# A change to a kernel

A Trainium2 kernel in raw Bass. Each change is traced through the code before it is run; then its result is given, and at the end why.

## The inputs

From the reference program:

~~~python
kernel_name = 'mk_adj_preln_d2_adj_r2_9b021c'
_drawn_inputs = setup_inputs
def setup_inputs(seed: int=0):
    np.random.seed(seed)
    _w = jnp.asarray
    def _rec_inputs():
        import jax
        import jax.numpy as jnp
        _gk = jax.random.key(seed)
        x = -0.0005207 + 1.001 * jax.random.normal(jax.random.fold_in(_gk, 1), (8192, 128), jnp.float32)
        _a = jax.random.bernoulli(jax.random.fold_in(_gk, 2), 0.00195312, (8192, 8192))
        _a = jnp.logical_or(_a, jnp.swapaxes(_a, -1, -2))
        _a = jnp.logical_or(_a, jnp.eye(8192, dtype=bool))
        adj = _a.astype(jnp.int32)
        return (x, adj)
    x, adj = _rec_inputs()
    def _L0_gnn_setup():
        import jax, jax.numpy as jnp
        import numpy as np
        N = 4096
        F_IN = 128
        F_OUT = 128
        ALPHA = 0.2
        NEG_BIG = -9000000000000000.0
        key = jax.random.key(seed)
        k1, k2, k3, k4 = jax.random.split(key, 4)
        h = jax.random.normal(k1, (N, F_IN), dtype=jnp.float32)
        adj = jax.random.randint(k2, (N, N), 0, 2, dtype=jnp.int32)
        W = jax.random.normal(k3, (F_IN, F_OUT), dtype=jnp.float32) * (1.414 / np.sqrt(F_IN))
        a = jax.random.normal(k4, (2 * F_OUT, 1), dtype=jnp.float32) * (1.414 / np.sqrt(2 * F_OUT))
        return {'h': h, 'adj': adj, 'W': W, 'a': a}
    _L0_gnn_all = _L0_gnn_setup()
    _L0_gnn_in = {k: v for k, v in _L0_gnn_all.items() if k in ('W', 'a')}
    del _L0_gnn_all
    def _L1_gnn_setup():
        import jax, jax.numpy as jnp
        import numpy as np
        N, D, H = (4096, 128, 128)
        KEEP_RATIO = 0.5
        TEMP = 1.0
        COS_EPS = 0.0001
        NEG = -9000000000000000.0
        def _cos_normalize(x):
            n = jnp.linalg.norm(x, axis=-1, keepdims=True)
            return x / jnp.maximum(n, COS_EPS)
        key = jax.random.key(seed)
        k1, k2, k3, k4 = jax.random.split(key, 4)
        features = jax.random.normal(k1, (N, D), dtype=jnp.float32)
        adj = jax.random.randint(k2, (N, N), 0, 2, dtype=jnp.int32)
        Wq = jax.random.normal(k3, (H, D), dtype=jnp.float32) * 0.001
        Wk = jax.random.normal(k4, (H, D), dtype=jnp.float32) * 0.001
        return {'features': features, 'adj': adj, 'Wq': Wq, 'Wk': Wk}
    _L1_gnn_all = _L1_gnn_setup()
    _L1_gnn_in = {k: v for k, v in _L1_gnn_all.items() if k in ('Wq', 'Wk')}
    del _L1_gnn_all
    return {'x': x, 'adj': adj, 'L0_gnn_W': _L0_gnn_in['W'], 'L0_gnn_a': _L0_gnn_in['a'], 'L1_gnn_Wq': _L1_gnn_in['Wq'], 'L1_gnn_Wk': _L1_gnn_in['Wk']}
def setup_inputs(seed=0):
    import zlib
    import numpy as np
    out = dict(_drawn_inputs(seed))
    spreads = {}
    factors = {}
    for name, (base, spread) in spreads.items():
        noise = np.random.default_rng([zlib.crc32(name.encode()), seed]).standard_normal(out[name].shape)
        drawn = base * np.exp(spread * noise) if base else spread * noise
        out[name] = jnp.asarray(drawn.astype(out[name].dtype))
    for name, factor in factors.items():
        out[name] = (out[name] * factor).astype(out[name].dtype)
    return out
~~~

## The kernel

This version passes the check below. Parts that the changes do not touch are left out, as marked.

~~~python
import numpy as np
import concourse.bass as bass
from concourse import mybir
from contextlib import ExitStack
F32, F16, I32 = mybir.dt.float32, mybir.dt.float16, mybir.dt.int32
ALU = mybir.AluOpType
ACT = mybir.ActivationFunctionType
AX = mybir.AxisListType
N, D, P = 8192, 128, 128
T = N // P
IW = 512
NI = N // IW
NJ = T // 2
STEP = 2048
RING = 4
RING0 = 8
LAG = 3
C0 = 1024
NC0 = N // C0
IT0 = C0 // P
U0 = T // (STEP // C0)
G0 = U0 // RING0
IT1 = IW // P
G1 = T // (STEP // IW) // RING
VW = D + 2
UW = 2 * D + 2
TG = T // 4
X_GROUPS = (0, 2, 4, 8, 12, TG)
LEAD = 7
EPS = 1e-5
ALPHA = 0.2
LIFT = 10.0
LIFT_V = 4.0
BELOW = 1.0 - 2.0 ** -11
EMPTY = 2.0 ** -110
COS_EPS = 1e-4
ZT = 4
ZR = 4
TINY = 1e-30
LIFT_H = 64.0
W_TOP = 4096.0
EARLY = 4
X1_EARLY = (0, 4, 7)
X1_LATE = (1, 5, 2, 6, 3)
FOLDS = (0, 16, 48, T)
LN = ("diff", "total", "m2", "dsq", "between", "var", "rstd", "nbias")
EPI0 = ("den", "elu", "x1", "stats") + LN + ("lo",)
EPI1 = ("some", "max", "recip", "scale", "keep", "kept", "lows", "y")
def graph_layers(nc, x, adj, w, wt, a, wqk, wkq, out):
    ctx = ExitStack()
    with ctx:
        def sb(name, shape, dt=F32):
            return ctx.enter_context(nc.sbuf_tensor(name, shape, dt))
        def sem(name):
            return ctx.enter_context(nc.semaphore(name))
        a_rows = nc.dram_tensor("a_rows", [T, P], F32, kind="Internal").ap()
        x1_dram = nc.dram_tensor("x1_dram", [P, N], F32, kind="Internal").ap()
        k_rows = nc.dram_tensor("k_rows", [T, P], F32, kind="Internal").ap()
        ident = sb("ident", [P, P])
# ... lines 60 to 64 left out
        empty_w = sb("empty_w", [P, P])
        v_sum = sb("v_sum", [P, D + 1])
# ... lines 67 to 78 left out
        den = sb("den", [P, 4, IT0])
# ... lines 80 to 89 left out
        v2 = v_buf[:, :].bitcast(F16)
# ... lines 91 to 94 left out
        z_buf = scratch[:, 0:C0]
# ... lines 96 to 102 left out
        k_row_sb = scratch[0:FOLDS[1], 14 * IW:14 * IW + P]
# ... lines 104 to 121 left out
        bank = ctx.enter_context(nc.psum_tensor("bank", [P, 8, 512], F32))
# ... lines 123 to 150 left out
        s_adj = [sem(f"adj_in{k}") for k in range(RING0)]
        s_sg = sem("mask_ready")
        s_p = sem("weights_ready")
        s_used = sem("weights_used")
        s_free = sem("layer0_sums_read")
        s_pre = sem("sums_preset")
        s_ev = sem("epilogue0_vector")
        s_neg = sem("negative_part_ready")
        s_uh = sem("h_high_ready")
        s_ea = sem("epilogue0_scalar")
        s_x1w = [sem(f"x1_written{p}") for p in range(NC0 // 2)]
        s_eh = sem("residual_h_ready")
        s_wkq = sem("wkq_in")
        s_m0 = sem("query_key_product_ready")
        s_wsum = sem("weight_sizes_summed")
# ... lines 166 to 176 left out
        s_rr = sem("key_factor_rows_copied")
# ... lines 178 to 190 left out
        s_ofree = sem("layer1_sums_read")
        s_fv = sem("epilogue1_vector")
        s_fin = sem("residual_in")
        s_out = sem("out_written")
        block = ctx.enter_context(nc.Block())
        def acc0(par, it):
            b, k = 3 * par + it // 3, it % 3
            return bank[:, b, k * (D + 1):(k + 1) * (D + 1)]
        def acc0_group(par, b):
            n = min(3, IT0 - 3 * b)
            return bank[:, 3 * par + b, 0:n * (D + 1)].rearrange("p (n c) -> p n c", n=n)
        def ht_bank(g):
            return bank[:, 6 + g % 2, :].bitcast(F16)
        def qk_pair(g):
            return 0 if g < EARLY else 2 * ((g - EARLY) % 2)
        def qk_banks(g):
            b = qk_pair(g)
            return bank[:, b:b + 2, :].rearrange("p b n -> p (b n)")
        def key_bank(i):
            return bank[:, 4 if i == 0 else 6 if i == 1 else 4 + 2 * ((i - 1) % 2), :]
        def both(g):
            return q_buf[:, :, bass.ds(g * IW, IW)]
        def acc1(par, it):
            return bank[:, 4 + 2 * par + it // 2, (it % 2) * UW:(it % 2) * UW + D + 1]
        def acc1_wide(par, it):
            return bank[:, 4 + 2 * par + it // 2, 0:UW]
        def slot(k, dt=F32):
            return ring[:, k, :].bitcast(dt) if dt != F32 else ring[:, k, :]
        def words0(k):
            return slot(k).rearrange("p (b j n) -> p b j n", b=2, j=2)
        def weights0(k, part):
            return slot(k, F16).rearrange("p (b j n s) -> p b j n s", b=2, j=2, s=2)[:, :, :, :, 1 - part]
        def chunks0(chunk):
            for c in range(NC0):
                chunk(c, c % 2)
        def chunks1(chunk):
            for i in range(NI):
                chunk(i, i % 2)
# ... lines 229 to 231 left out
            def load_x(i):
                q = slice(X_GROUPS[i] * IW, X_GROUPS[i + 1] * IW)
                sp.dma_start(xs[:, q], x[:, q]).then_inc(s_x[i], 16)
# ... lines 235 to 244 left out
            def load0(c, j, k):
                sp.dma_start(slot(k, I32).rearrange("p (b j n) -> p b j n", b=2, j=1),
                             adj_lanes[:, bass.ds(2 * c, 2), bass.ds(j, 1), :]).then_inc(s_adj[k], 16)
            def load1(i, j, k):
                sp.dma_start(adj_ring[:, k, :].rearrange("p (b j n) -> p b j n", b=1, j=2),
                             adj_lanes[:, bass.ds(i, 1), bass.ds(2 * j, 2), :]).then_inc(s_adj[k], 16)
# ... lines 251 to 256 left out
            def load_r(c, par):
                row = a_flat[bass.ds(c * C0, C0)].rearrange("(o n) -> o n", o=1)
                sp.dma_start(r_ring[:, par, :], row.to_broadcast([P, C0])).then_inc(s_rin[par], 16)
# ... lines 260 to 263 left out
                def group(g):
                    for k in range(RING0):
                        sp.wait_ge(s_used, U0 * c + RING0 * (g - 1) + k + 1)
                        load0(c, RING0 * g + k, k)
# ... lines 268 to 292 left out
                def group(g):
                    for k in range(RING):
                        sp.wait_ge(s_m, RING * (G1 * i + g - 1) + k + 1)
                        load1(i, RING * g + k, k)
# ... lines 297 to 337 left out
        def _(act):
            act.wait_ge(s_wa, 1)
            nc.scalar.activation(w_ext[:, D:VW], bank[:, 7, 0:2], ACT.Copy).then_inc(s_wa_sb, 1)
            def copy_h1t(g, start=False):
                act.wait_ge(s_h1t, g + 1)
                if not start:
                    act.wait_ge(s_wh, g - 1)
                nc.scalar.activation(ht_ring[:, g % 2, :], bank[:, g % 2, :], ACT.Relu,
                                     accum_out=h_sums[:, g:g + 1]).then_inc(s_h1c, 1)
            def evac1(g):
                act.wait_ge(s_wh, g + 1)
                for b in range(2):
                    src = bank[:, 2 + 2 * (g % 2) + b, 0:2 * VW].rearrange("p (n c) -> p n c", n=2)
                    ins = nc.scalar.activation(v0[:, 4 * g + 2 * b:4 * g + 2 * b + 2, :], src, ACT.Copy)
                ins.then_inc(s_whc, 1)
            def root1(q):
                act.wait_ge(s_stat, len(LN) * q + LN.index("var") + 1)
                nc.scalar.activation(small[:, 4, 16 * q:16 * q + 16], small[:, 3, 16 * q:16 * q + 16],
                                     ACT.Sqrt).then_inc(s_sd, 1)
# ... lines 357 to 368 left out
            def mask0(c, u):
                k = u % RING0
                act.wait_ge(s_adj[k], 16 * (G0 * c + u // RING0 + 1))
                act.nop(nofuse=True)
                nc.scalar.activation(slot(k), slot(k, I32), ACT.Sign).then_inc(s_sg, 1)
            mask0(0, 0)
            act.wait_ge(s_vsum, 1)
            nc.scalar.activation(v_sum[:, 0:D], bank[:, 6, 0:D], ACT.Copy).then_inc(s_vsum, 1)
            act.wait_ge(s_at, 1)
            act.wait_ge(s_ab, 13)
            nc.scalar.activation(at_sb, bank[0:T, 7, 0:P], ACT.Exp, bias=shift[0:T, 1:2]).then_inc(s_atc, 1)
            nc.scalar.activation(th_col[:, :], th_col[:, :], ACT.Exp, bias=shift[:, 1:2]).then_inc(s_exp0, 1)
            act.wait_ge(s_ab, 16)
            nc.scalar.activation(f_col[:, :], f_col[:, :], ACT.Exp, bias=shift[:, 4:5]).then_inc(s_exp0, 1)
            def value_high(q):
                act.wait_ge(s_vz, q + 1)
                nc.scalar.activation(v2_tiles[:, ZT * q:ZT * q + ZT, 0:D + 1], vz_ring[:, q % ZR, :, :],
                                     ACT.Copy).then_inc(s_vh, 1)
            def sizes():
                act.wait_ge(s_w, 64)
                nc.scalar.activation(w_tmp[:, 0:2 * D], wqk_sb[:, :], ACT.Abs, accum_out=w_scale[:, 0:1]).then_inc(s_wsum, 1)
                act.wait_ge(s_m0, 1)
                nc.scalar.activation(m_sb[:, :], bank[:, 7, 0:D], ACT.Copy).then_inc(s_wk, 1)
                nc.scalar.activation(w_tmp[:, 2 * D:3 * D], bank[:, 7, 0:D], ACT.Abs, accum_out=w_scale[:, 1:2]).then_inc(s_wsum, 1)
            def preset(par):
                for i in range(3):
                    g = acc0_group(par, i)
                    ins = nc.scalar.activation(g, v_sum[:, :].unsqueeze(1).to_broadcast([P, g.shape[1], D + 1]),
                                               ACT.Copy, scale=EMPTY)
                ins.then_inc(s_pre, 1)
            def epilogue(c, par):
                at = lambda step: len(EPI0) * c + EPI0.index(step) + 1
                def quotient():
                    act.wait_ge(s_ev, at("den"))
                    for it in range(IT0):
                        ins = nc.scalar.activation(z_buf[:, it * P:(it + 1) * P], acc0(par, it)[:, 0:D], ACT.Copy,
                                                   scale=den[:, 0, it:it + 1])
                    ins.then_inc(s_free, 1)
                    if not (isinstance(c, int) and c == NC0 - 1):
                        act.wait_ge(s_free, c + 1)
                        act.nop(nofuse=True)
                        preset(par)
                def exponential():
                    act.wait_ge(s_free, c + 1)
                    nc.scalar.activation(e_buf, z_buf, ACT.Relu, scale=-1.0).then_inc(s_neg, 1)
                    act.wait_ge(s_neg, c + 1)
                    nc.scalar.activation(e_buf, e_buf, ACT.Exp, scale=-1.0).then_inc(s_ea, 1)
                def root():
                    if c in X1_EARLY:
                        act.wait_ge(s_ev, at("x1"))
                        act.dma_start(x1_dram[:, bass.ds(c * C0, C0)], xs[:, bass.ds(c * C0, C0)]).then_inc(
                            s_x1w[c % (NC0 // 2)], 16)
                    act.wait_ge(s_ev, at("var"))
                    nc.scalar.activation(small[:, 4, 0:IT0], small[:, 3, 0:IT0], ACT.Sqrt,
                                         scale=1.0 / (LIFT_H * LIFT_H)).then_inc(s_ea, 1)
                def normalised(lo=0, hi=IT0):
                    if lo == 0:
                        act.wait_ge(s_ev, at("nbias"))
                    act.nop(nofuse=True)
                    for it in range(lo, hi):
                        ins = nc.scalar.activation(h_buf[:, it * P:(it + 1) * P], xs[:, bass.ds(c * C0 + it * P, P)],
                                                   ACT.Relu, bias=nbias[:, c * IT0 + it:c * IT0 + it + 1],
                                                   scale=rstd[:, c * IT0 + it:c * IT0 + it + 1])
                    if hi < IT0:
                        return
                    ins.then_inc(s_ea, 1)
                    act.wait_ge(s_ea, 3 * c + 3)
                    nc.scalar.activation(u_buf[:, bass.ds(c * IT0, IT0), 0:D], h_buf.rearrange("p (t f) -> p t f", f=D),
                                         ACT.Copy).then_inc(s_uh, 1)
                return quotient, exponential, root, normalised
            def chunk(c, par):
                first = isinstance(c, int) and c == 0
                if first:
                    parts = {2 * (q - ZR) + 2: (lambda q=q: value_high(q)) for q in range(ZR, T // ZT)}
                    parts[25] = lambda: preset(1)
                    value_high(0)
                    value_high(1)
                    mask0(0, 1)
                    for q in range(2, ZR):
                        value_high(q)
                else:
                    parts = dict(zip((5, 9, 13, 17), epilogue(c - 1, 1 - par)))
                    if c == 1:
                        parts[24] = sizes
                for u in range(2 if first else 0, U0):
                    mask0(c, u)
                    if u in parts:
                        parts[u]()
            chunks0(chunk)
            def copy_ht(g):
                act.wait_ge(s_x1w[g // 4], 32)
                act.wait_ge(s_ht, g + 1)
                nc.scalar.activation(both(g), ht_bank(g).rearrange("p (s n) -> p s n", s=2), ACT.Copy).then_inc(s_hc[0], 1)
            def square(g):
                act.wait_ge(s_qk, g + 1)
                if g >= 2:
                    act.wait_ge(s_hs, g - 1)
                nc.scalar.activation(sq_ring[:, g % 2, :], qk_banks(g), ACT.Square).then_inc(s_sq, 1)
            def roots(b):
                act.wait_ge(s_red, FOLDS[b + 1] // 4)
                cols = norms[:, :, FOLDS[b]:FOLDS[b + 1]]
                nc.scalar.activation(cols, cols, ACT.Sqrt).then_inc(s_nr, 1)
            def key_high(i):
                act.wait_ge(s_ks, i + 1)
                nc.scalar.activation(k_buf[:, 0, i * IW:(i + 1) * IW], e_t, ACT.Copy).then_inc(s_hi, 1)
            def load_factors(i):
                act.wait_ge(s_lo, i)
                act.wait_ge(s_rw, 16 if i * IT1 < FOLDS[1] else 32)
                row = k_rows.rearrange("t p -> (t p)")[i * IW:(i + 1) * IW].rearrange("(o n) -> o n", o=1)
                act.dma_start(e_t, row.to_broadcast([P, IW])).then_inc(s_rk, 16)
            quotient, exponential, ln_root, normalised = epilogue(NC0 - 1, 1)
            copy_ht(0)
# ... lines 481 to 512 left out
            def exps(n, k, halves=(0, 1)):
                for hf in halves:
                    act.wait_ge(s_s, 2 * n + hf + 1)
                    for m in range(2):
                        j = 4 * (n % (T // 4)) + 2 * hf + m
                        ins = nc.scalar.activation(p_ring[:, k, (2 * hf + m) * IW:(2 * hf + m + 1) * IW],
                                                   bank[:, 2 * hf + m, :], ACT.Exp, scale=q_scale[:, j:j + 1])
                    ins.then_inc(s_e, 1)
            def high_part(n, k):
                act.wait_ge(s_m, n + 1)
                nc.scalar.activation(hl_buf[:, 0, k, :], p_ring[:, k, :], ACT.Copy).then_inc(s_ph, 1)
            def epilogue1(i, par):
                at = lambda step: len(EPI1) * i + EPI1.index(step) + 1
                def quotient():
                    act.wait_ge(s_fv, at("scale"))
                    act.wait_ge(s_lo, min(i + 3, NI))
                    for it in range(IT1):
                        ins = nc.scalar.activation(e_t[:, it * P:(it + 1) * P], acc1(par, it)[:, 0:D], ACT.Copy,
                                                   scale=den[:, 3, it:it + 1])
                    ins.then_inc(s_ofree, 1)
                def store():
                    act.wait_ge(s_fv, at("y"))
                    act.dma_start(out[:, bass.ds(i * IW, IW)], e_y).then_inc(s_out, 16)
                return quotient, store
            def residual(i):
                act.dma_start(e_x1, x1_dram[:, bass.ds(i * IW, IW)]).then_inc(s_fin, 16)
            def residual_h(i):
                act.wait_ge(s_fin, 16 * (i + 1))
                for it in range(IT1):
                    f, t = slice(it * P, (it + 1) * P), i * IT1 + it
                    ins = nc.scalar.activation(e_h[:, f], e_x1[:, f], ACT.Relu, bias=nbias[:, t:t + 1], scale=rstd[:, t:t + 1])
                ins.then_inc(s_eh, 1)
# ... lines 545 to 574 left out
        def _(dve):
            V = nc.vector
# ... lines 577 to 589 left out
            def scale_bias(lo, hi, at, done, base=0):
                to = slice(base + lo, base + hi)
                V.reciprocal(rstd[:, to], small[:, 4, lo:hi]).then_inc(done, 1)
                dve.wait_ge(done, at("rstd"))
                V.scalar_tensor_tensor(nbias[:, to], small[:, 1, lo:hi], -0.5, rstd[:, to],
                                       ALU.mult, ALU.mult).then_inc(done, 1)
            def norm1(g):
                if g >= 2:
                    dve.wait_ge(s_h1t, g - 1)
                for k in range(3):
                    t = 4 * g + k
                    ins = V.tensor_scalar(h_ring[:, g % 2, k * P:(k + 1) * P], xs[:, t * P:(t + 1) * P],
                                          rstd[:, t:t + 1], nbias[:, t:t + 1], ALU.mult, ALU.add)
                ins.then_inc(s_h1, 1)
            ln_at = lambda q: (lambda step: len(LN) * q + LN.index(step) + 1)
            def statistics(g):
                if g >= TG:
                    return
                if g in X_GROUPS:
                    dve.wait_ge(s_x[X_GROUPS.index(g)], 16)
                for t in range(4 * g, 4 * g + 4):
                    ins = V.bn_stats(stats1[:, t, :], xs[:, t * P:(t + 1) * P])
                ins.then_inc(s_stats, 1)
            def quarter_variance(q):
                dve.wait_ge(s_stats, 4 * (q + 1))
                variance(stats1, 16 * q, 16 * q + 16, ln_at(q), s_stat)
            def quarter_scales(q):
                dve.wait_ge(s_sd, q + 1)
                scale_bias(16 * q, 16 * q + 16, ln_at(q), s_stat)
# ... lines 619 to 656 left out
            dve.wait_ge(s_ab, 11)
            V.tensor_tensor(f_col[:, :], f_col[:, :], v0[:, :, D + 1], ALU.add).then_inc(s_ab, 1)
            dve.wait_ge(s_ab, 12)
            V.scalar_tensor_tensor(shift[:, 3:4], shift[:, 2:3], 0.0, top_b, ALU.max, ALU.add).then_inc(s_ab, 1)
            dve.wait_ge(s_ab, 15)
            V.tensor_scalar(shift[:, 4:5], shift[:, 3:4], -1.0, LIFT_V, ALU.mult, ALU.add).then_inc(s_ab, 1)
            def split_words(word, x, done, first):
                halves = word.bitcast(F16).rearrange("p (n s) -> p n s", s=2)
                V.tensor_scalar(halves[:, :, 1], x, BELOW, None, ALU.mult).then_inc(done, 1)
                dve.wait_ge(done, first)
                V.tensor_tensor(halves[:, :, 0], x, halves[:, :, 1], ALU.subtract).then_inc(done, 1)
            dve.wait_ge(s_atc, 1)
# ... lines 669 to 673 left out
            def value_scaled(q):
                if q >= ZR:
                    dve.wait_ge(s_vl, q - ZR + 1)
                f4 = f_col[:, ZT * q:ZT * q + ZT].unsqueeze(2).to_broadcast([P, ZT, D + 1])
                V.tensor_tensor(vz_ring[:, q % ZR, :, :], v0[:, ZT * q:ZT * q + ZT, 0:D + 1], f4,
                                ALU.mult).then_inc(s_vz, 1)
            def value_low(q):
                dve.wait_ge(s_vh, q + 1)
                tiles = v2_tiles[:, ZT * q:ZT * q + ZT, :]
                V.tensor_tensor(tiles[:, :, VW:VW + D + 1], vz_ring[:, q % ZR, :, :], tiles[:, :, 0:D + 1],
                                ALU.subtract).then_inc(s_vl, 1)
            def epilogue(c, par):
                at = lambda step: len(EPI0) * c + EPI0.index(step) + 1
                def denominators():
                    dve.wait_ge(s_used, U0 * (c + 1))
                    for b in range(3):
                        g = acc0_group(par, b)
                        ins = V.reciprocal(den[:, 0, 3 * b:3 * b + g.shape[1]], g[:, :, D])
                    ins.then_inc(s_ev, 1)
                def residual():
                    dve.wait_ge(s_ea, 3 * c + 1)
                    V.scalar_tensor_tensor(z_buf, z_buf, 0.0, e_buf, ALU.max, ALU.add).then_inc(s_ev, 1)
                    dve.wait_ge(s_ev, at("elu"))
                    x1 = xs[:, bass.ds(c * C0, C0)]
                    V.scalar_tensor_tensor(x1, z_buf, -1.0, x1, ALU.add, ALU.add).then_inc(s_ev, 1)
                def moments():
                    dve.wait_ge(s_ev, at("x1"))
                    dve.nop(nofuse=True)
                    for it in range(IT0):
                        ins = V.bn_stats(stats2[:, it, :], xs[:, bass.ds(c * C0 + it * P, P)])
                    ins.then_inc(s_ev, 1)
                    dve.wait_ge(s_ev, at("stats"))
                    variance(stats2, 0, IT0, at, s_ev)
                def scales():
                    dve.wait_ge(s_ea, 3 * c + 2)
                    scale_bias(0, IT0, at, s_ev, c * IT0)
                def split():
                    dve.wait_ge(s_ea, 3 * c + 3)
                    h8 = h_buf.rearrange("p (t f) -> p t f", f=D)
                    hi = u_buf[:, bass.ds(c * IT0, IT0), 0:D]
                    dve.wait_ge(s_uh, c + 1)
                    V.tensor_tensor(u_buf[:, bass.ds(c * IT0, IT0), D + 2:UW], h8, hi, ALU.subtract).then_inc(s_ev, 1)
                return denominators, residual, moments, scales, split
            def split_weights():
                dve.wait_ge(s_wtop, 1)
                tops, scales = w_scale[:, 2:4], w_scale[:, 4:6]
                V.tensor_scalar(tops, tops, TINY, 1.0 / W_TOP, ALU.max, ALU.mult).then_inc(s_wk, 1)
                dve.wait_ge(s_wk, 2)
                V.reciprocal(scales, tops).then_inc(s_wk, 1)
                dve.wait_ge(s_wk, 3)
                for src, tmp, col in ((wqk_sb, 0, 4), (m_sb, 2 * D, 5)):
                    n = src.shape[1]
                    V.tensor_scalar(w_tmp16[:, 2 * tmp:2 * tmp + n], src[:, :], w_scale[:, col:col + 1], None,
                                    ALU.mult).then_inc(s_wk, 1)
                dve.wait_ge(s_wk, 5)
                for src, tmp, col in ((wqk_sb, 0, 4), (m_sb, 2 * D, 5)):
                    n = src.shape[1]
                    V.scalar_tensor_tensor(w_tmp16[:, 2 * tmp + n:2 * tmp + 2 * n], src[:, :], w_scale[:, col:col + 1],
                                           w_tmp16[:, 2 * tmp:2 * tmp + n], ALU.mult, ALU.subtract).then_inc(s_wk, 1)
                V.tensor_scalar(w_scale[:, 0:1], w_scale[:, 4:5], LIFT_H * COS_EPS, None, ALU.mult).then_inc(s_wk, 1)
                V.tensor_tensor(w_scale[:, 1:2], w_scale[:, 4:5], w_scale[:, 4:5], ALU.mult).then_inc(s_wk, 1)
                dve.wait_ge(s_wk, 9)
                V.tensor_copy(wqk_sb[:, :], w_tmp16[:, 0:4 * D].bitcast(F32)).then_inc(s_wk, 1)
                V.tensor_copy(m_sb[:, :], w_tmp16[:, 4 * D:6 * D].bitcast(F32)).then_inc(s_wk, 1)
                V.tensor_tensor(w_scale[:, 1:2], w_scale[:, 1:2], w_scale[:, 3:4], ALU.mult).then_inc(s_wk, 1)
            def chunk(c, par):
                first = isinstance(c, int) and c == 0
# ... lines 741 to 743 left out
                    value_scaled(0)
                    for q in range(1, ZR):
                        value_scaled(q)
                        value_low(q - 1)
                    value_low(ZR - 1)
                else:
                    parts = dict(zip((3, 10, 11, 15, 19), epilogue(c - 1, 1 - par)))
                    if c == 1:
                        parts[27] = split_weights
                dve.wait_ge(s_rin[par], 8 * c + 16 - 8 * par)
                dve.nop(nofuse=True)
                for u in range(U0):
                    k = u % RING0
# ... lines 757 to 767 left out
            def copy_ht(g):
                dve.wait_ge(s_x1w[g // 4], 32)
                dve.wait_ge(s_ht, g + 1)
                V.tensor_copy(both(g), ht_bank(g).rearrange("p (s n) -> p s n", s=2)).then_inc(s_hc[1], 1)
            def norm_sums(g):
                dve.wait_ge(s_hs, g + 1)
                V.reduce_sum(norms[:, :, 4 * g:4 * g + 4].rearrange("p s t -> p t s"),
                             half_ring[:, g % 2, :].rearrange("p (t s f) -> p t s f", t=4, s=2), AX.X).then_inc(s_red, 1)
            def factors(b):
                dve.wait_ge(s_nr, b + 1)
                cols = slice(FOLDS[b], FOLDS[b + 1])
                V.tensor_scalar(norms[:, :, cols], norms[:, :, cols], w_scale[:, 0:1], None, ALU.max).then_inc(s_nf, 1)
                dve.wait_ge(s_nf, 3 * b + 1)
                V.reciprocal(k_scale[:, cols], norms[:, 1, cols])
                V.reciprocal(q_scale[:, cols], norms[:, 0, cols]).then_inc(s_nf, 1)
                dve.wait_ge(s_nf, 3 * b + 2)
                V.tensor_scalar(k_scale[:, cols], k_scale[:, cols], w_scale[:, 1:2], None, ALU.mult).then_inc(s_nf, 1)
            def copy_rows(b):
                dve.wait_ge(s_tr, b + 1)
                if b == 0:
                    V.tensor_copy(k_row_sb, bank[0:FOLDS[1], 2, 0:P]).then_inc(s_rr, 1)
                else:
                    V.tensor_copy(k_rows_sb, bank[0:T, 7, 0:P]).then_inc(s_rr, 1)
            def key_scaled(i):
                dve.wait_ge(s_kt, i + 1)
                dve.wait_ge(s_rk, 16 * (i + 1))
                V.tensor_tensor(e_t, key_bank(i), e_t, ALU.mult).then_inc(s_ks, 1)
            def key_low(i):
                dve.wait_ge(s_hi, i + 1)
                V.tensor_tensor(k_buf[:, 1, i * IW:(i + 1) * IW], e_t, k_buf[:, 0, i * IW:(i + 1) * IW],
                                ALU.subtract).then_inc(s_lo, 1)
            denominators, residual, moments, scales, split = epilogue(NC0 - 1, 1)
            copy_ht(1)
            norm_sums(0)
            norm_sums(1)
            copy_ht(3)
            norm_sums(2)
            norm_sums(3)
            copy_ht(5)
            factors(0)
            denominators()
            copy_rows(0)
            copy_ht(7)
            residual()
            norm_sums(4)
            norm_sums(5)
            moments()
            copy_ht(9)
# ... lines 816 to 831 left out
            def mask(n, k, turn):
                dve.wait_ge(s_e, 2 * n + 2)
                dve.wait_ge(s_adj[k], 16 * (SN0 + turn + 1))
                V.scalar_tensor_tensor(p_ring[:, k, :], adj_ring[:, k, :], 0.0, p_ring[:, k, :],
                                       ALU.is_gt, ALU.mult).then_inc(s_m, 1)
            def low_part(n, k):
                dve.wait_ge(s_ph, n + 1)
                V.tensor_tensor(hl_buf[:, 1, k, :], p_ring[:, k, :], hl_buf[:, 0, k, :],
                                ALU.subtract).then_inc(s_pl, 1)
# ... lines 841 to 845 left out
                def factors():
                    dve.wait_ge(s_pv, RING * G1 * (i + 1))
                    V.tensor_scalar(c22(1), s, 0.0, 0.5 / LIFT_H, ALU.is_gt, ALU.mult).then_inc(s_fv, 1)
                    V.tensor_scalar(c22(0), s, TINY, None, ALU.max).then_inc(s_fv, 1)
                    dve.wait_ge(s_fv, at("max"))
                    V.reciprocal(c4(2), c4(0)).then_inc(s_fv, 1)
                    dve.wait_ge(s_fv, at("recip"))
                    V.tensor_tensor(c4(3), c4(2), c4(1), ALU.mult).then_inc(s_fv, 1)
                    V.tensor_scalar(c4(0), c4(1), -1.0, 1.0 / LIFT_H, ALU.mult, ALU.add).then_inc(s_fv, 1)
                def kept():
                    dve.wait_ge(s_fv, at("keep"))
                    dve.wait_ge(s_eh, i + 1)
                    if i == 0:
                        dve.wait_ge(s_rw, 32)
                    else:
                        dve.wait_ge(s_out, 16 * i)
                    for it in range(IT1):
                        f = slice(it * P, (it + 1) * P)
                        ins = V.scalar_tensor_tensor(e_y[:, f], e_h[:, f], den[:, 0, it:it + 1], e_x1[:, f],
                                                     ALU.mult, ALU.add)
                    ins.then_inc(s_fv, 1)
                def total():
                    dve.wait_ge(s_fv, at("kept"))
                    dve.wait_ge(s_ofree, i + 1)
                    for it in range(0, IT1, 2):
                        f = slice(it * P, (it + 1) * P)
                        ins = V.scalar_tensor_tensor(e_y[:, f], acc1_wide(par, it)[:, D + 2:UW], den[:, 3, it:it + 1],
                                                     e_y[:, f], ALU.mult, ALU.add)
                    ins.then_inc(s_fv, 1)
                    dve.wait_ge(s_fv, at("lows"))
                    V.tensor_tensor(e_y, e_y, e_t, ALU.add).then_inc(s_fv, 1)
# ... lines 877 to 903 left out
        def _(pe):
# ... lines 905 to 908 left out
            def transpose(dst, src, done):
                for k in range(4):
                    f = slice(k * P, (k + 1) * P)
                    ins = nc.tensor.transpose(dst[:, f], src[:, f], ident[:, :])
                ins.then_inc(done, 1)
            def t1(g, r, start=False):
                pe.wait_ge(s_h1, g + 1)
                pe.wait_ge(s_h1p, g + 1)
                if not start:
                    pe.wait_ge(s_h1c, g - 1)
                transpose(bank[:, r, :], h_ring[:, r, :], s_h1t)
            def project(g, r, start=False):
                pe.wait_ge(s_h1c, g + 1)
                if not start:
                    pe.wait_ge(s_whc, g - 1)
                for k in range(4):
                    ins = mm(bank[:, 2 + 2 * r + k // 2, (k % 2) * VW:(k % 2 + 1) * VW],
                             ht_ring[:, r, k * P:(k + 1) * P], w_ext[:, :], start=True, stop=True)
                ins.then_inc(s_wh, 1)
# ... lines 928 to 941 left out
            mm(bank[:, 6, 0:D], h_sums[:, TG:TG + 1].to_broadcast([P, P]), w_ext[:, 0:D],
               start=True, stop=True).then_inc(s_vsum, 1)
            pe.wait_ge(s_ab, 8)
            nc.tensor.transpose(bank[0:T, 7, 0:P], ab_col[:, 0, :], ident[:, :]).then_inc(s_at, 1)
            pe.wait_ge(s_whc, T // 4)
            pe.wait_ge(s_const, 2)
            parts = ((0, 0), (0, 1), (1, 0))
            def t2(g):
                pe.wait_ge(s_ev, len(EPI0) * (g // 2) + EPI0.index("lo") + 1)
                if g == 0:
                    pe.wait_ge(s_ident, 3)
                if g >= 2:
                    pe.wait_ge(s_hc[g % 2], g // 2)
                for part in range(2):
                    for k in range(4):
                        ins = nc.tensor.transpose(ht_bank(g)[:, part * IW + k * P:part * IW + (k + 1) * P],
                                                  u_buf[:, 4 * g + k, part * (D + 2):part * (D + 2) + D], ident16[:, :])
                ins.then_inc(s_ht, 1)
            def qk(g):
                pe.wait_ge(s_hc[g % 2], g // 2 + 1)
                if g == 0:
                    pe.wait_ge(s_wk, 12)
                    pe.wait_ge(s_free, NC0 - 1)
                elif g <= EARLY:
                    pe.wait_ge(s_sq, g)
                elif g == EARLY + 1:
                    pe.wait_ge(s_rr, 1)
                    pe.wait_ge(s_free, NC0)
                else:
                    pe.wait_ge(s_sq, g - 1)
                for k in range(4):
                    for x, (hs, ws) in enumerate(parts):
                        ins = mm(qk_banks(g)[:, k * 2 * D:(k + 1) * 2 * D],
                                 q_buf[:, hs, g * IW + k * P:g * IW + (k + 1) * P], wqk16[:, ws, :],
                                 start=(x == 0), stop=(x == 2))
                ins.then_inc(s_qk, 1)
            def transpose_factors(b):
                pe.wait_ge(s_nf, 3 * b + 3)
                if b == 0:
                    dst = bank[0:FOLDS[1], 2, 0:P]
                    ins = nc.tensor.transpose(dst, k_scale[:, 0:FOLDS[1]], ident[:, :])
                else:
                    ins = nc.tensor.transpose(bank[0:T, 7, 0:P], k_scale[:, :], ident[:, :])
                ins.then_inc(s_tr, 1)
            def keys(i):
                if i >= 3:
                    pe.wait_ge(s_fv, len(EPI1) * (i - 3) + EPI1.index("lows") + 1)
                elif i == 2:
                    pe.wait_ge(s_ks, 2)
                for x, (hs, ms) in enumerate(parts):
                    ins = mm(key_bank(i), m16[:, ms, :], q_buf[:, hs, i * IW:(i + 1) * IW], start=(x == 0), stop=(x == 2))
                ins.then_inc(s_kt, 1)
            def chunk(c, par):
# ... lines 995 to 998 left out
                def group(g, peeled=False):
                    for k in range(RING0):
                        u = RING0 * g + k
                        if last and u in early:
                            for step, which in early[u]:
                                step(which)
                        if peeled and k == 0 and not first:
                            pe.wait_ge(s_pre, c)
                        if first:
                            pe.wait_ge(s_vl, 4 * g + k // 2 + 1)
                        pe.wait_ge(s_p, U0 * c + u + 1)
                        for jj in range(2):
                            j = 2 * u + jj
                            for it in range(IT0):
                                f = slice((it % 4) * P, (it % 4 + 1) * P)
                                for ps, us in parts:
                                    ins = mm(acc0(par, it), weights0(k, ps)[:, it // 4, jj, f],
                                             v2[:, bass.ds((2 * j + us) * VW, D + 1)],
                                             start=False, stop=False, skip_group_check=True)
                        ins.then_inc(s_used, 1)
                if first:
                    pe.wait_ge(s_vsum, 2)
                    for it in range(IT0):
                        mm(acc0(par, it), empty_w[:, :], v_sum[:, :], start=it % 3 == 0, stop=False, skip_group_check=True)
                group(0, peeled=True)
                if c == 1:
                    pe.wait_ge(s_wkq, 16)
                    mm(bank[:, 7, 0:D], wkq_sb[:, 0:D], wkq_sb[:, D:2 * D], start=True, stop=True).then_inc(s_m0, 1)
                if last:
                    for g in range(1, G0):
                        group(g)
                else:
# ... lines 1031 to 1097 left out
def kernel(x, adj, L0_gnn_W, L0_gnn_a, L1_gnn_Wq, L1_gnn_Wk):
    import concourse.bacc as bacc
    from concourse.bass_utils import run_bass_kernel_spmd
    def lanes(m):
        return np.ascontiguousarray(np.asarray(m).reshape(T, P, D).transpose(1, 0, 2).reshape(P, N))
# ... lines 1103 to 1113 left out
    args = [nc.dram_tensor(n, v.shape, mybir.dt.from_np(v.dtype), kind="ExternalInput").ap() for n, v in arrays.items()]
    args.append(nc.dram_tensor("out", (P, N), F32, kind="ExternalOutput").ap())
# ... lines 1116 to 1120 left out
~~~

## The check

Each version is built for the chip and then run in the instruction-level simulator with its race detector on. The run must end, and the outputs must be finite and agree with the reference within bounds. A version can fail by a data race, a semaphore race, a deadlock, NaN or inf, wrong values, a read of memory that it has not written, or a refusal by the build. The simulator fills memory that was never written with NaN and refuses most reads of bytes that still belong to an earlier tile.

## Change 1, to the kernel above

~~~diff
--- before.py
+++ after.py
@@ -23,6 +23,7 @@
 IT1 = IW // P
 G1 = T // (STEP // IW) // RING
 VW = D + 2
+WIDE = VW + D + 1
 UW = 2 * D + 2
 TG = T // 4
 X_GROUPS = (0, 2, 4, 8, 12, TG)
@@ -44,7 +45,7 @@
 X1_LATE = (1, 5, 2, 6, 3)
 FOLDS = (0, 16, 48, T)
 LN = ("diff", "total", "m2", "dsq", "between", "var", "rstd", "nbias")
-EPI0 = ("den", "elu", "x1", "stats") + LN + ("lo",)
+EPI0 = ("densum", "den", "low", "elu", "x1", "stats") + LN + ("lo",)
 EPI1 = ("some", "max", "recip", "scale", "keep", "kept", "lows", "y")
 def graph_layers(nc, x, adj, w, wt, a, wqk, wkq, out):
     ctx = ExitStack()
@@ -154,6 +155,7 @@
         s_used = sem("weights_used")
         s_free = sem("layer0_sums_read")
         s_pre = sem("sums_preset")
+        s_ds = sem("denominators_summed")
         s_ev = sem("epilogue0_vector")
         s_neg = sem("negative_part_ready")
         s_uh = sem("h_high_ready")
@@ -194,20 +196,21 @@
         s_out = sem("out_written")
         block = ctx.enter_context(nc.Block())
         def acc0(par, it):
-            b, k = 3 * par + it // 3, it % 3
-            return bank[:, b, k * (D + 1):(k + 1) * (D + 1)]
-        def acc0_group(par, b):
-            n = min(3, IT0 - 3 * b)
-            return bank[:, 3 * par + b, 0:n * (D + 1)].rearrange("p (n c) -> p n c", n=n)
+            k = it % 2
+            return bank[:, 4 * par + it // 2, k * WIDE:k * WIDE + D + 1]
+        def acc0_wide(par, it):
+            return bank[:, 4 * par + it // 2, 0:WIDE]
+        def acc0_column(par, col):
+            return bank[:, 4 * par:4 * par + 4, col]
         def ht_bank(g):
-            return bank[:, 6 + g % 2, :].bitcast(F16)
+            return bank[:, 2 + g % 2, :].bitcast(F16)
         def qk_pair(g):
-            return 0 if g < EARLY else 2 * ((g - EARLY) % 2)
+            return 0 if g < EARLY else 4 * ((g - EARLY) % 2)
         def qk_banks(g):
             b = qk_pair(g)
             return bank[:, b:b + 2, :].rearrange("p b n -> p (b n)")
         def key_bank(i):
-            return bank[:, 4 if i == 0 else 6 if i == 1 else 4 + 2 * ((i - 1) % 2), :]
+            return bank[:, 7 if i == 0 else 6 if i == 1 else 4 + 2 * ((i - 1) % 2), :]
         def both(g):
             return q_buf[:, :, bass.ds(g * IW, IW)]
         def acc1(par, it):
@@ -391,9 +394,13 @@
                 nc.scalar.activation(m_sb[:, :], bank[:, 7, 0:D], ACT.Copy).then_inc(s_wk, 1)
                 nc.scalar.activation(w_tmp[:, 2 * D:3 * D], bank[:, 7, 0:D], ACT.Abs, accum_out=w_scale[:, 1:2]).then_inc(s_wsum, 1)
             def preset(par):
-                for i in range(3):
-                    g = acc0_group(par, i)
-                    ins = nc.scalar.activation(g, v_sum[:, :].unsqueeze(1).to_broadcast([P, g.shape[1], D + 1]),
+                sums = bank[:, 4 * par:4 * par + 4, 0:WIDE + D + 1]
+                nc.scalar.activation(sums[:, :, D + 1:WIDE].rearrange("p b (s n) -> p b s n", s=2),
+                                     ident[:, 0:D // 2 + 1].unsqueeze(1).unsqueeze(1).to_broadcast([P, 4, 2, D // 2 + 1]),
+                                     ACT.Copy, scale=0.0)
+                for k in range(2):
+                    ins = nc.scalar.activation(sums[:, :, k * WIDE:k * WIDE + D + 1],
+                                               v_sum[:, :].unsqueeze(1).to_broadcast([P, 4, D + 1]),
                                                ACT.Copy, scale=EMPTY)
                 ins.then_inc(s_pre, 1)
             def epilogue(c, par):
@@ -404,15 +411,13 @@
                         ins = nc.scalar.activation(z_buf[:, it * P:(it + 1) * P], acc0(par, it)[:, 0:D], ACT.Copy,
                                                    scale=den[:, 0, it:it + 1])
                     ins.then_inc(s_free, 1)
-                    if not (isinstance(c, int) and c == NC0 - 1):
-                        act.wait_ge(s_free, c + 1)
-                        act.nop(nofuse=True)
-                        preset(par)
                 def exponential():
-                    act.wait_ge(s_free, c + 1)
+                    act.wait_ge(s_ev, at("low"))
                     nc.scalar.activation(e_buf, z_buf, ACT.Relu, scale=-1.0).then_inc(s_neg, 1)
                     act.wait_ge(s_neg, c + 1)
                     nc.scalar.activation(e_buf, e_buf, ACT.Exp, scale=-1.0).then_inc(s_ea, 1)
+                    if c != NC0 - 1:
+                        preset(par)
                 def root():
                     if c in X1_EARLY:
                         act.wait_ge(s_ev, at("x1"))
@@ -440,7 +445,11 @@
                 first = isinstance(c, int) and c == 0
                 if first:
                     parts = {2 * (q - ZR) + 2: (lambda q=q: value_high(q)) for q in range(ZR, T // ZT)}
-                    parts[25] = lambda: preset(1)
+                    def second_set():
+                        act.wait_ge(s_wsum, 2)
+                        preset(1)
+                    parts[24] = sizes
+                    parts[25] = second_set
                     value_high(0)
                     value_high(1)
                     mask0(0, 1)
@@ -448,8 +457,6 @@
                         value_high(q)
                 else:
                     parts = dict(zip((5, 9, 13, 17), epilogue(c - 1, 1 - par)))
-                    if c == 1:
-                        parts[24] = sizes
                 for u in range(2 if first else 0, U0):
                     mask0(c, u)
                     if u in parts:
@@ -686,9 +693,18 @@
                 at = lambda step: len(EPI0) * c + EPI0.index(step) + 1
                 def denominators():
                     dve.wait_ge(s_used, U0 * (c + 1))
-                    for b in range(3):
-                        g = acc0_group(par, b)
-                        ins = V.reciprocal(den[:, 0, 3 * b:3 * b + g.shape[1]], g[:, :, D])
+                    V.tensor_copy(den[:, 1, 1:IT0:2], acc0_column(par, WIDE + D))
+                    V.tensor_copy(den[:, 2, 0:IT0:2], acc0_column(par, VW + D)).then_inc(s_ev, 1)
+                    dve.wait_ge(s_ev, at("densum"))
+                    V.tensor_tensor(den[:, 1, 0:IT0:2], acc0_column(par, D), den[:, 2, 0:IT0:2], ALU.add).then_inc(s_ds, 1)
+                    dve.wait_ge(s_ds, c + 1)
+                    V.reciprocal(den[:, 0, :], den[:, 1, :]).then_inc(s_ev, 1)
+                def negative():
+                    dve.wait_ge(s_free, c + 1)
+                    for it in range(0, IT0, 2):
+                        f = slice(it * P, (it + 1) * P)
+                        ins = V.scalar_tensor_tensor(z_buf[:, f], acc0_wide(par, it)[:, VW:VW + D], den[:, 0, it:it + 1],
+                                                     z_buf[:, f], ALU.mult, ALU.add)
                     ins.then_inc(s_ev, 1)
                 def residual():
                     dve.wait_ge(s_ea, 3 * c + 1)
@@ -713,7 +729,7 @@
                     hi = u_buf[:, bass.ds(c * IT0, IT0), 0:D]
                     dve.wait_ge(s_uh, c + 1)
                     V.tensor_tensor(u_buf[:, bass.ds(c * IT0, IT0), D + 2:UW], h8, hi, ALU.subtract).then_inc(s_ev, 1)
-                return denominators, residual, moments, scales, split
+                return denominators, negative, residual, moments, scales, split
             def split_weights():
                 dve.wait_ge(s_wtop, 1)
                 tops, scales = w_scale[:, 2:4], w_scale[:, 4:6]
@@ -747,7 +763,7 @@
                         value_low(q - 1)
                     value_low(ZR - 1)
                 else:
-                    parts = dict(zip((3, 10, 11, 15, 19), epilogue(c - 1, 1 - par)))
+                    parts = dict(zip((3, 7, 10, 11, 15, 19), epilogue(c - 1, 1 - par)))
                     if c == 1:
                         parts[27] = split_weights
                 dve.wait_ge(s_rin[par], 8 * c + 16 - 8 * par)
@@ -785,7 +801,7 @@
             def copy_rows(b):
                 dve.wait_ge(s_tr, b + 1)
                 if b == 0:
-                    V.tensor_copy(k_row_sb, bank[0:FOLDS[1], 2, 0:P]).then_inc(s_rr, 1)
+                    V.tensor_copy(k_row_sb, bank[0:FOLDS[1], 6, 0:P]).then_inc(s_rr, 1)
                 else:
                     V.tensor_copy(k_rows_sb, bank[0:T, 7, 0:P]).then_inc(s_rr, 1)
             def key_scaled(i):
@@ -796,7 +812,7 @@
                 dve.wait_ge(s_hi, i + 1)
                 V.tensor_tensor(k_buf[:, 1, i * IW:(i + 1) * IW], e_t, k_buf[:, 0, i * IW:(i + 1) * IW],
                                 ALU.subtract).then_inc(s_lo, 1)
-            denominators, residual, moments, scales, split = epilogue(NC0 - 1, 1)
+            denominators, negative, residual, moments, scales, split = epilogue(NC0 - 1, 1)
             copy_ht(1)
             norm_sums(0)
             norm_sums(1)
@@ -806,6 +822,7 @@
             copy_ht(5)
             factors(0)
             denominators()
+            negative()
             copy_rows(0)
             copy_ht(7)
             residual()
@@ -950,6 +967,7 @@
                 pe.wait_ge(s_ev, len(EPI0) * (g // 2) + EPI0.index("lo") + 1)
                 if g == 0:
                     pe.wait_ge(s_ident, 3)
+                    pe.wait_ge(s_ev, len(EPI0) * (NC0 - 2) + EPI0.index("low") + 1)
                 if g >= 2:
                     pe.wait_ge(s_hc[g % 2], g // 2)
                 for part in range(2):
@@ -961,12 +979,12 @@
                 pe.wait_ge(s_hc[g % 2], g // 2 + 1)
                 if g == 0:
                     pe.wait_ge(s_wk, 12)
-                    pe.wait_ge(s_free, NC0 - 1)
+                    pe.wait_ge(s_ev, len(EPI0) * (NC0 - 2) + EPI0.index("low") + 1)
                 elif g <= EARLY:
                     pe.wait_ge(s_sq, g)
                 elif g == EARLY + 1:
                     pe.wait_ge(s_rr, 1)
-                    pe.wait_ge(s_free, NC0)
+                    pe.wait_ge(s_ev, len(EPI0) * (NC0 - 1) + EPI0.index("low") + 1)
                 else:
                     pe.wait_ge(s_sq, g - 1)
                 for k in range(4):
@@ -978,7 +996,8 @@
             def transpose_factors(b):
                 pe.wait_ge(s_nf, 3 * b + 3)
                 if b == 0:
-                    dst = bank[0:FOLDS[1], 2, 0:P]
+                    pe.wait_ge(s_ev, len(EPI0) * (NC0 - 1) + EPI0.index("low") + 1)
+                    dst = bank[0:FOLDS[1], 6, 0:P]
                     ins = nc.tensor.transpose(dst, k_scale[:, 0:FOLDS[1]], ident[:, :])
                 else:
                     ins = nc.tensor.transpose(bank[0:T, 7, 0:P], k_scale[:, :], ident[:, :])
@@ -1011,7 +1030,10 @@
                             j = 2 * u + jj
                             for it in range(IT0):
                                 f = slice((it % 4) * P, (it % 4 + 1) * P)
-                                for ps, us in parts:
+                                if it % 2 == 0:
+                                    mm(acc0_wide(par, it), weights0(k, 0)[:, it // 4, jj, f],
+                                       v2[:, bass.ds(2 * j * VW, WIDE)], start=False, stop=False, skip_group_check=True)
+                                for ps, us in parts[2:] if it % 2 == 0 else parts:
                                     ins = mm(acc0(par, it), weights0(k, ps)[:, it // 4, jj, f],
                                              v2[:, bass.ds((2 * j + us) * VW, D + 1)],
                                              start=False, stop=False, skip_group_check=True)
@@ -1019,9 +1041,9 @@
                 if first:
                     pe.wait_ge(s_vsum, 2)
                     for it in range(IT0):
-                        mm(acc0(par, it), empty_w[:, :], v_sum[:, :], start=it % 3 == 0, stop=False, skip_group_check=True)
+                        mm(acc0(par, it), empty_w[:, :], v_sum[:, :], start=it % 2 == 0, stop=False, skip_group_check=True)
                 group(0, peeled=True)
-                if c == 1:
+                if first:
                     pe.wait_ge(s_wkq, 16)
                     mm(bank[:, 7, 0:D], wkq_sb[:, 0:D], wkq_sb[:, D:2 * D], start=True, stop=True).then_inc(s_m0, 1)
                 if last:
~~~

### Trace

1. The diff in order.
   - `WIDE = VW + D + 1` is new: 130 + 129 = 259.
   - `EPI0` gains "densum" and "low", so it has 14 steps for `s_ev` instead of 12. Semaphore `s_ds` is new.
   - `acc0` moves from three accumulators per bank (banks 0-2 and 3-5) to two per bank (banks 0-3 and 4-7). `acc0_wide` and `acc0_column` are new.
   - `ht_bank` moves from 6/7 to 2/3, the second `qk_pair` from 2 to 4, and `key_bank(0)` from 4 to 7.
   - `preset` is rewritten over four banks. It leaves `quotient` and goes to the end of `exponential`.
   - ACT `chunk`: `sizes` moves from chunk 1 to chunk 0 at `parts[24]`, and `parts[25]` becomes `second_set`.
   - DVE: new `denominators`, new `negative`, and parts at 3, 7, 10, 11, 15, 19. `copy_rows(0)` reads bank 6.
   - PE: `t2`, `qk` and `transpose_factors` wait on "low". The high weights use one wide matmul for even `it`. The start flags use `it % 2`. The `m_sb` product moves to chunk 0.

2. PSUM widths. Even `it` takes columns 0:259 through `acc0_wide`; odd `it` takes 259:388. 388 fp32 are 1552 bytes, inside the 2048-byte bank, and the wide output of 259 is below 512. `it` = 7 with `par` = 1 gives bank 4 + 3 = 7. The layout fits.

3. Wide operand: is column 129 of a `v2` tile finite? `value_high` writes 0:129 and `value_low` writes 130:259 of each tile, so fp16 column 129 is written by neither. How `v0` and `v2_tiles` lie on `v_buf` is left out. The product lands in PSUM column 129, which `acc0_wide(...)[:, VW:VW + D]` (130:258) and the columns 128, 258 and 387 never read. A finite or odd value there would stay out of the results; whether it was written cannot be settled from the printed lines.

4. Written bits. In chunk 0, `start=it % 2 == 0` clears each of banks 0-3 once, and odd `it` then finds clear bits and overwrites. The first wide matmul accumulates on 0:129 and overwrites 129:259. For bank 7, the product matmul with `start=True` clears the bank and sets only columns 0:128. `preset(1)` does not set bits, as the Trainium skill says under PSUM, so some preset words are overwritten by chunk 1. What is lost is `EMPTY` = 2^-110 times `v_sum`; since `adj` includes the identity, every row has a real weight. That is numerically harmless.

5. Epilogue sums. `den[:, 1, 1:8:2]` takes column 387 (`WIDE + D`, 259 + 128) and `den[:, 2, 0:8:2]` takes column 258. After `densum`, row 1 even takes column 128 plus row 2, under `s_ds`; then the reciprocal reads row 1. The odd half of row 1 is covered by the same queue's `densum` increment on the following copy. Each `tensor_tensor` has one PSUM input. `negative` waits `s_free >= c + 1`, so `z_buf` holds the quotient. These close.

6. `preset(par)` inside `exponential` follows `act.wait_ge(s_ev, at("low"))`. "low" comes after `denominators` and `negative` in DVE order and after `s_free`, so every reader of those banks has finished. PE of chunk c waits `s_pre >= c`: one from `preset(1)`, then one per epilogue. For c = 7 that is 1 + 6 presets from epilogues 0 to 5. The counts fit.

7. Moved product in chunk 0. PE writes bank 7 after `group(0, peeled=True)`. Does the earlier ACT read for `at_sb` precede it? DVE waits `s_atc` 1 before its value work, and PE waits `s_vl` for the tiles of group 0, so that read has ended. `sizes` on ACT waits `s_m0` 1, which needs only group 0, that is masks u = 0 to 7, already issued. The DMA side of `s_wkq` is left out.

8. ACT parts in chunk 0, by key. The dictionary is
   `{2 * (q - ZR) + 2: (lambda q=q: value_high(q)) for q in range(ZR, T // ZT)}`.
   T = 8192 / 128 = 64, ZT = 4, so `T // ZT` = 16 and q runs 4 to 15. First: q = 4 gives key 2. Middle: q = 9 gives key 12. Last: q = 15 gives 2 * 11 + 2 = 24. Does the new `parts[24] = sizes` fall on a taken key? It does. The assignment replaces the lambda for q = 15. In the version before, only `parts[25]` was added here, and 25 is odd, so no key collided.

9. Is `value_high(15)` called anywhere else? The prologue calls `value_high(0)`, `value_high(1)` and then q = 2, 3; the remaining entries cover 4 to 14. The ACT loop `if u in parts: parts[u]()` calls `sizes` at u = 24. In the printed lines `s_vh` is incremented only by `value_high`, so it ends at 15.

10. Who needs the sixteenth? `value_low(q)` begins `dve.wait_ge(s_vh, q + 1)`; q = 15 wants 16. PE in chunk 0 runs `pe.wait_ge(s_vl, 4 * g + k // 2 + 1)`: g = 0, k = 0 wants 1; g = 2, k = 0 wants 9; g = 3, k = 6 wants 12 + 3 + 1 = 16, at u = 30. `s_vl` rises once per `value_low`, and 16 calls are needed. Part of DVE `chunk` is left out, but any place of `value_low(15)` stops DVE at `s_vh` 16, and without it PE stops at u = 30 all the same.

11. Does the stop spread? PE never issues u = 30, so `s_used` stays at or below 30. DVE `denominators` for chunk 0 needs `s_used` 32, and the SP reloads need the later counts. ACT can still run `sizes`, `second_set` and some masks, then waits on adjacency or on chunk 0's `den`. No wait in the chain has another increment, so nothing releases it.

12. Later places, briefly. `t2(0)` and `qk(0)` wait for "low" of chunk 6, whose accumulator is banks 0-3, matching banks 2/3 and 0/1. `transpose_factors(0)` waits for "low" of chunk 7 before bank 6, and `qk(5)` takes banks 4/5 under the same condition. `copy_rows(0)` comes after `negative()` on DVE, so no cycle arises there.

13. Weighing. The lost `value_high(15)` holds on every schedule and stops the run inside chunk 0. The unseen placement of `wkq_sb` and `w_tmp`, now used one chunk earlier while `vz_ring` is live, is a possible race but is not shown. The forecast is a hang: DVE waiting for `s_vh` 16 and PE for `s_vl` 16.

Verdict before the run: it deadlocks (chance of passing: 3 in 100).

### Result

The version deadlocked.

~~~text
DeadlockException: Deadlock detected!
simulate(): machine quiescent with 43 timeline(s) still parked — deadlock:
  core 0 I-10697: parked on SemWait { wait: SyncWait { sync_type: semaphore, id: 142, ant_name: Some("weights_ready"), wait_mode: sem_ge_imm, wait_value: Some(26), wait_reg: None }, receive_overhead_ns: 29 }
  core 0 I
~~~

## Trying a fix

Steps 8 to 10 found this fault: `parts[24] = sizes` replaces `value_high(15)`, so `s_vh` stops at 15. The message adds the place: PE is parked on `weights_ready` 26, its `s_p` wait for u = 25, before the u = 30 of step 10. The rest is cut.

~~~diff
--- before.py
+++ after.py
@@ -447,7 +447,7 @@
                     parts = {2 * (q - ZR) + 2: (lambda q=q: value_high(q)) for q in range(ZR, T // ZT)}
                     def second_set():
+                        sizes()
                         act.wait_ge(s_wsum, 2)
                         preset(1)
-                    parts[24] = sizes
                     parts[25] = second_set
                     value_high(0)
~~~

Key 24 calls `value_high(15)` again, so `s_vh` can reach 16. Key 25 then runs `sizes` before `preset(1)`, which keeps the bank 7 product read before it is overwritten. PE issues that product after group 0, so `s_m0` does not depend on this later part. The remaining risk is the left-out placement of `w_tmp`, `m_sb` and `wkq_sb`, used one chunk earlier beside a live `vz_ring`; a race hidden by the hang may show. Chance of passing: 62 in 100.

The patched version passed the check.

The run confirms that the patch cures the fault; the patched version was not run on a chip. It adds no wait. `sizes` runs after `mask0(0, 25)` instead of `mask0(0, 24)`, which gives up none of the change. The forecast's risk about `w_tmp`, `m_sb`, `wkq_sb` and `vz_ring` was a guess at left-out lines, and no race showed in this run. The printed lines show no second place to mend.

## Why change 1 failed

The deciding rule comes from the code: a semaphore wait whose last increment is never issued cannot end. Before the change, chunk 0's table gained only the odd key 25, and `sizes` sat in chunk 1's table, whose other keys are 5, 9, 13 and 17. A chip would hang too (not run); the Trainium skill's page on hangs names unsatisfiable semaphore waits as a cause.

The trace in hindsight. The verdict before the run was right, and by the right cause. Steps 8 to 10 decided it.

Step 1 miscounts `EPI0`: with the eight names of `LN` it had 13 steps and now has 15, not 12 and 14. No later step uses that count.

Step 13 is false in "PE for `s_vl` 16": PE was parked on `weights_ready` 26, which is u = 25, before the `s_vl` 16 wait at u = 30. Step 10 gave u = 30 only for the case without `value_low(15)`, which is sound. DVE at `s_vh` 16 stays likely, as part of its `chunk` is left out.

The patched version keeps the `v2` column 129 of step 3 and the earlier `m_sb` product that step 13 feared; the simulator accepted both. Steps 3, 7 and 13 rested partly on left-out lines.

To carry over. When work is added to a step table keyed by loop index, list every key the table already holds, including those a comprehension generates up to its last trip. An overwritten entry removes its semaphore increment along with its work.
